# A change to a kernel

A Trainium2 kernel in raw Bass. Each change is traced through the code before it is run; then its result is given, and at the end why.

## The inputs

From the reference program:

~~~python
kernel_name = 'mk_gnn_preln_d4_gnn_r32_5a5eee'
~~~

The reference program's inputs, by name, type and shape:

~~~text
x: float32 [50000, 128]
src: int32 [50000]
dst: int32 [50000]
edge_weight: float32 [50000]
L0_gnn_W1: float32 [128, 128]
L0_gnn_b1: float32 [128]
L0_gnn_W2: float32 [128, 128]
L0_gnn_b2: float32 [128]
L1_gnn_W: float32 [128, 256]
L1_gnn_b: float32 [128]
L2_gnn_W_self1: float32 [128, 256]
L2_gnn_W_neigh1: float32 [128, 256]
L2_gnn_b1: float32 [256]
L2_gnn_W_self2: float32 [256, 128]
L2_gnn_W_neigh2: float32 [256, 128]
L2_gnn_b2: float32 [128]
L3_gnn_We1: float32 [257, 128]
L3_gnn_be1: float32 [128]
L3_gnn_We2: float32 [128, 128]
L3_gnn_be2: float32 [128]
L3_gnn_Wu1: float32 [256, 128]
L3_gnn_bu1: float32 [128]
L3_gnn_Wu2: float32 [128, 128]
L3_gnn_bu2: float32 [128]
L3_gnn_gamma: float32 [128]
L3_gnn_beta: float32 [128]
~~~

## The kernel

This version passes the check below. Parts that the changes do not touch are left out, as marked.

~~~python
from contextlib import ExitStack
import concourse.bass as bass
from concourse import mybir
F32 = mybir.dt.float32
F16 = mybir.dt.float16
I32 = mybir.dt.int32
ALU = mybir.AluOpType
ACT = mybir.ActivationFunctionType
ds = bass.ds
P = 128
NODES = 50000
EDGES = 50000
BLOCKS = 392
TILES = 392
NP = BLOCKS * P
PAD_NODE = NP - 1
FULL = NODES // P
# ... lines 18 to 23 stand in the diff
NLOADS = 24
TABW = [512, STEPS - 512, TILES]
Q4 = 4
BC = BLOCKS // Q4
GROUPS = BLOCKS // Q4
# ... lines 29 to 35 stand in the diff
assert STEPS % US == 0 and WINS == GROUPS and TILES == GC * GROUPS and FULL % Q4 == 2
class Chain:
    def __init__(self, eng, sem):
        self.eng, self.sem, self.done, self.i, self.k, self.per = eng, sem, 0, None, 0, 0
# ... lines 40 to 45 left out
    def link(self, ins):
        ins.then_inc(self.sem, 1)
        if self.i is None:
            self.done += 1
            self.eng.wait_ge(self.sem, self.done)
        else:
            self.k += 1
            self.eng.wait_ge(self.sem, self.i * self.per + (self.done - self.first * self.per + self.k))
def staggered(eng, parts, chain=None, links=0):
# ... lines 55 to 57 left out
        for lag, do in parts:
# ... lines 59 to 70 left out
        for lag, do in parts:
            if n - lag < GROUPS:
                do(*divmod(n - lag, 2))
def program(nc, a, out):
    with ExitStack() as ctx, ExitStack() as early:
        def sb(name, shape, dt=F32):
            return ctx.enter_context(nc.sbuf_tensor(name, shape, dt))
        def tmp(name, shape, dt=F32):
            return early.enter_context(nc.sbuf_tensor(name, shape, dt))
        def sem(name):
            return ctx.enter_context(nc.semaphore(name))
        def pair(name):
            return [sem(f"{name}{k}") for k in range(2)]
        def dram(name, shape, dt=F32):
            return nc.dram_tensor(name, shape, dt).ap()
        edges = dram("edges_by_block", [NP, 4], I32)
        tabs = [dram("table_a", [NP, P]), dram("table_b", [NP, P])]
        q_tab = dram("table_dst", [NP, P])
        states = {d: dram(f"state{d}", [GROUPS, P, W4]) for d in (2, 3, 4, 5)}
        h3_d = dram("h3_turned", [GROUPS, P, W4])
# ... lines 91 to 97 stand in the diff
            return t.rearrange("p (j d) -> p j d", j=Q4)
        def four(t):
            return t[:, :].rearrange("p (o d) -> p o d", o=1).broadcast_to([P, Q4, P])
        ident = sb("ident", [P, P])
        lane = sb("lane", [P, P])
        zero_h = sb("zero_h", [P, W4], F16)
# ... lines 104 to 111 stand in the diff
        w1 = sb("w1", [P, P]); w2 = sb("w2", [P, P]); wlT = sb("wlT", [P, 2, P])
        w31 = sb("w31", [P, 2, 2 * P])
        ws1, wn1 = w31[:, 0, :], w31[:, 1, :]
        w42 = sb("w42", [P, 2, 2, P])
        we1 = sb("we1", [P, 2, P])
        wu1 = sb("wu1", [P, 2, P]); wu2 = sb("wu2", [P, P])
        b1col = sb("b1col", [P, 2]); bu1col = sb("bu1col", [P, 1])
        b1bc = sb("b1bc", [P, P]); we1c = sb("we1c", [P, P])
        wm = sb("wm", [P, P]); cm = sb("cm", [1, P])
        b2bc = sb("b2bc", [P, P]); gam = sb("gam", [P, P]); bet = sb("bet", [P, P]); lbbc = sb("lbbc", [P, P])
        sb2bc = sb("sb2bc", [P, P]); be1bc = sb("be1bc", [P, P]); bu2bc = sb("bu2bc", [P, P])
        XB = sb("XB", [P, 2, W4]); Z = sb("Z", [P, 2, W4]); HO = sb("HO", [P, 2, W4]); HT = sb("HT", [P, 2, W4])
        T1 = sb("T1", [P, 2, W4]); T2 = sb("T2", [P, 2, W4])
# ... lines 125 to 143 left out
        dgT = tmp("dgT", [BC, W4])
        ge = tmp("ge", [BC, 512])
# ... lines 146 to 153 stand in the diff
        pack = [tmp(f"pack{k}", [P, CH, 4], I32) for k in range(2)]
        e_in = tmp("e_in", [BC, Q4, P * 4], I32); e_f = tmp("e_f", [BC, P]); e_dst = tmp("e_dst", [BC, Q4, P])
# ... lines 156 to 172 stand in the diff
        s_deg = sem("degrees_read"); s_cnt = sem("block_counts")
        s_cd = sem("count_diag"); s_cr = sem("count_rows"); s_pr = sem("precedence"); s_ro = sem("rank_sums")
        s_pm = sem("permutation"); s_dt = sem("degrees_turned"); s_dd = sem("degrees_turned_read"); s_dp = sem("degrees_permuted")
        s_dg = sem("degree_rank_order"); s_dgt = sem("degree_rows"); s_dgc = sem("degree_rows_read"); s_dr = sem("degree_rows_stored")
        s_tabm = sem("table_products"); s_tabr = sem("table_reads"); s_ge = sem("table_masks")
        s_diag = sem("diag_made"); s_base = sem("rank_bases"); s_rk = sem("rank_onehots")
        s_rank = sem("rank_products"); s_rr = sem("rank_reads"); s_pack = pair("rows_packed")
        s_scat = pair("rows_placed"); s_el = sem("sorted_loaded"); s_ec = sem("sorted_cast")
# ... lines 181 to 187 stand in the diff
        link_v = sem("vector_link")
        s_var = sem("variances_made"); s_sd = sem("deviations_made"); s_pre = sem("rows_prepared"); s_ho = sem("rows_normed"); s_tr = sem("rows_turned"); s_ht = sem("turned_copied")
        s_mm = sem("products_made"); s_t1 = sem("table_copied"); s_t2 = sem("state_added")
        s_mma = sem("hidden_products"); s_hid = sem("hidden_made"); s_z6 = sem("updated_normed"); s_nrm = sem("updated_scaled"); s_fin = sem("output_made")
        s_es = sem("edges_summed"); s_gl = sem("messages_made")
        in_ = pair("rows_loaded"); late = pair("late_loaded")
        st = pair("table_stored"); sv = pair("state_stored"); sh = pair("turned_stored"); sq = pair("dst_stored")
# ... lines 195 to 200 left out
        def at(d, w):
            return GROUPS * sum(ONE[w][:d])
        def turns(d, w, i=0):
            return i * TURN[w][min(d, 6)] + TURNS * sum(TURN[w][:d])
        def need(eng, s, value):
            if not isinstance(value, int) or value > 0:
                eng.wait_ge(s, value)
        def settled(eng, d):
            for what, sems in (("st", st), ("sv", sv), ("sh", sh), ("sq", sq)):
                for k in range(2):
                    need(eng, sems[k], turns(d + 1, what))
        why = "counts of edges and blocks bound every entry"
        def entries(eng, table, n, most):
            return [nc.s_assert_within(v, 0, most, skip_runtime_bounds_check_because=why) for v in
                    nc.values_load_multi_w_load_instructions(table, engines=[eng.engine], min_val=0, max_val=most,
                                                             skip_runtime_bounds_check_because=why)[1]]
# ... lines 217 to 222 stand in the diff
        @block.sync
        def _(sp):
# ... lines 225 to 287 left out
            def placed(d, table, buf, ready, done):
                def do(i, b):
                    g = 2 * i + b
                    sp.wait_ge(ready[0], g + (at(d, ready[1]) + 1))
                    stand(sp)
                    for j, r in enumerate(spots(g)):
                        sp.dma_start(table[ds(r, P), :], q(buf[:, b, :])[:, j, :]).then_inc(done[b], 16)
                return do
            def whole_rows(d, table, buf, ready, done):
                def do(i, b):
                    g = 2 * i + b
                    sp.wait_ge(ready[0], g + (at(d, ready[1]) + 1))
                    stand(sp)
                    sp.dma_start(table[g], buf[:, b, :]).then_inc(done[b], 16)
                return do
            def loaded(d, table, buf, free, done):
                def do(i, b):
                    g = 2 * i + b
                    need(sp, free[0], g + (at(d, free[1]) - 1))
                    stand(sp)
                    sp.dma_start(buf[:, b, :] if len(buf.shape) == 3 else buf[:, b, 0, :], table[g]).then_inc(done[b], 16)
                return do
# ... lines 310 to 319 stand in the diff
                        part = slice((j - 2) * (REST // 2), (j - 1) * (REST // 2))
                        sp.dma_start(q(XB[:, b, :])[part, 2, :], rest(2)[part]).then_inc(in_[b], 16)
# ... lines 322 to 339 stand in the diff
            sp.wait_ge(s_dr, 16)
            sp.wait_ge(win_done, 5 * WINS)
            sp.dma_start(tab_p[:, :, :], steps_d[:, :, :]).then_inc(s_steps, 16)
# ... lines 343 to 481 left out
        def _(act):
            def copy(dst_, src_):
                return nc.scalar.activation(dst_, src_, ACT.Copy)
            def normed(d, src_):
                def do(i, b):
                    g = 2 * i + b
                    act.wait_ge(s_pre, g + (at(d, "pre") + 1))
                    need(act, s_tr, g + (at(d, "tr") - 1))
                    if d == 3:
# ... lines 491 to 497 stand in the diff
                            last = nc.scalar.activation(q(HO[:, b, :])[:, j, :], cell, ACT.Relu, bias=BI[:, b, j:j + 1], scale=SC[:, b, j:j + 1])
                    last.then_inc(s_ho, 1)
                return do
            def deviations(d, free):
                def do(i, b):
                    g = 2 * i + b
                    act.wait_ge(s_var, g + (at(d, "var") + 1))
                    need(act, free[0], g + free[1] - 1)
                    stand(act)
                    nc.scalar.activation(SD[:, b, :], MV[:, b, :, 1], ACT.Sqrt, bias=epsc[:, 0:1]).then_inc(s_sd, 1)
                return do
            def turned(d):
                def do(i, b):
                    g = 2 * i + b
                    act.wait_ge(s_tr, g + (at(d, "tr") + 1))
                    if d in (4, 6):
                        need(act, s_mma, g + (at(d, "mma") - 1))
                    elif d != 3:
                        need(act, s_mm, g + (at(d, "mm") - 1))
# ... lines 517 to 523 stand in the diff
                    g = 2 * i + b
# ... lines 525 to 557 stand in the diff
                need(act, s_mm, g + (at(4, "mm") - 1))
                stand(act)
                nc.scalar.activation(H[:, b, 0, :], ps[4], ACT.Relu, bias=b1col[:, 0:1])
                nc.scalar.activation(H[:, b, 1, :], ps[5], ACT.Relu, bias=b1col[:, 1:2]).then_inc(s_hid, 1)
# ... lines 562 to 568 stand in the diff
                stand(act)
                nc.scalar.activation(ES[:, b, :], ES[:, b, :], ACT.Gelu).then_inc(s_gl, 1)
            def hidden6(i, b):
# ... lines 572 to 575 left out
                nc.scalar.activation(H[:, b, 1, :], ps[4], ACT.Gelu, bias=bu1col[:, 0:1]).then_inc(s_hid, 1)
            def normed6(i, b):
                g = 2 * i + b
                act.wait_ge(s_z6, g + 1)
# ... lines 580 to 588 left out
        def _(pe):
# ... lines 590 to 642 left out
            with pe.Fori(0, TILES // (2 * CH)) as i:
                for c in range(2 * CH):
                    bank = ps[4 + c % 2][:, 0:BLOCKS]
# ... lines 646 to 651 left out
            for kind in range(3):
# ... lines 653 to 655 left out
                for c in range(Q4):
                    pe.wait_ge(s_ge, n + 1)
                    n += 1
                    mm(ps[6 + kind % 2][:, 0:w], ones[0:BC, :], ge[:, 0:w], start=(c == 0), stop=(c == Q4 - 1)).then_inc(s_tabm, 1)
            def turn_rows(d, src_):
                def do(i, b):
                    g = 2 * i + b
                    if d in (4, 6):
                        pe.wait_ge(s_pre, g + (at(d, "pre") + 1))
                    else:
# ... lines 666 to 672 stand in the diff
                def do(i, b):
                    g = 2 * i + b
                    pe.wait_ge(s_ht, g + (at(d, "ht") + 1))
# ... lines 676 to 678 left out
                    for j in range(Q4):
# ... lines 680 to 682 left out
                        else:
                            half = ps[4 + 2 * b + j // 2][:, (j % 2) * 2 * P:(j % 2 + 1) * 2 * P]
# ... lines 685 to 688 left out
            for n in range(3 * Q4):
# ... lines 690 to 692 left out
                nc.tensor.transpose(ps[n % 2][:, 0:BC], e_f[:, :], ident[0:BC, 0:BC]).then_inc(s_et, 1)
            for c in range(Q4):
# ... lines 695 to 698 left out
                pe.wait_ge(s_sel, 2 * c + 2)
                for h, (lo, hi) in enumerate(((0, 512), (512, STEPS))):
# ... lines 701 to 709 stand in the diff
                        tab_p[0:1, ds(w, 1), :].rearrange("o w k -> o (w k)"), engines=[pe.engine], min_val=0, max_val=1 << 26,
# ... lines 711 to 720 stand in the diff
                        source = M[:, :, :].rearrange("p t d -> p (t d)")
                    else:
# ... lines 723 to 735 stand in the diff
                pe.wait_ge(in_[b], turns(4, "in", i) + 16)
                need(pe, s_hid, g + at(4, "hid"))
                for h in range(2):
                    mm(ps[4 + h], ws1[:, h * P:(h + 1) * P], Z[:, b, :], start=True, stop=False)
                    last = mm(ps[4 + h], wn1[:, h * P:(h + 1) * P], HT[:, b, :], start=False, stop=True)
                last.then_inc(s_mma, 1)
            def out4(i, b):
                g = 2 * i + b
                pe.wait_ge(s_hid, g + (at(4, "hid") + 1))
                need(pe, s_t1, g + at(4, "t1"))
                need(pe, s_t2, g + at(4, "t2"))
                for j in range(Q4):
                    half = ps[6 + j // 2][:, (j % 2) * 2 * P:(j % 2 + 1) * 2 * P]
# ... lines 749 to 756 stand in the diff
                pe.wait_ge(in_[b], turns(6, "in", i) + 32)
                need(pe, s_hid, g + at(6, "hid"))
                mm(ps[4], wu1[:, 0, :], H[:, b, 0, :], start=True, stop=False)
                mm(ps[4], wm[:, :], HT[:, b, :], start=False, stop=False)
                mm(ps[4], cm[:, :], RB[b], start=False, stop=True).then_inc(s_mma, 1)
            def out6(i, b):
                g = 2 * i + b
                pe.wait_ge(s_hid, g + (at(6, "hid") + 1))
# ... lines 765 to 772 left out
        def _(dve):
            v = nc.vector
            chain = Chain(dve, link_v)
# ... lines 776 to 908 left out
            by_win = lambda t: t.rearrange("o (w k) -> o w k", k=US)
            wide = lambda t: t.rearrange("o (w k) -> o w k", k=1).broadcast_to([1, WINS, US])
# ... lines 911 to 918 left out
            v.tensor_scalar(tab_t0[:, 0:WINS], by_win(t_i[:, :])[:, :, 0], 7, None, ALU.logical_shift_left)
            v.tensor_scalar(tab_p[:, :, 0:US], by_win(t_i[:, :]), RING - 1, 7, ALU.bitwise_and, ALU.logical_shift_left)
# ... lines 921 to 942 stand in the diff
                    last = v.bn_aggr(MV[:, b, j, :], ST[:, b, j, :])
                last.then_inc(s_var, 1)
            def coefficients(d, done, scale=None):
                def do(i, b):
                    g = 2 * i + b
                    dve.wait_ge(s_sd, g + (at(d, "sd") + 1))
                    if d == 6:
                        need(dve, s_nrm, g - 1)
                    else:
                        need(dve, s_ho, g + (at(d, "ho") - 1))
                    link(v.reciprocal(SC[:, b, :], SD[:, b, :]))
                    if scale is not None:
                        link(v.tensor_tensor(SC[:, b, :], SC[:, b, :], scale[:, ds(g * Q4, Q4)], ALU.mult))
                    v.scalar_tensor_tensor(BI[:, b, :], MV[:, b, :, 0], -1.0, SC[:, b, :], ALU.mult, ALU.mult).then_inc(done, 1)
                return do
            def pre0(i, b):
# ... lines 959 to 965 stand in the diff
            for n in range(3 * Q4):
                k, c = divmod(n, Q4)
                part = slice(c * BC, (c + 1) * BC)
# ... lines 969 to 977 left out
            for c in range(Q4):
# ... lines 979 to 983 left out
                v.tensor_scalar(sel[:, 1, :], b_row[0:BC, :], rho[:, c:c + 1], None, ALU.is_equal).then_inc(s_sel, 1)
            dve.wait_ge(s_selm, 2 * Q4)
            link(v.tensor_copy(dstrel[:, 0:512], ps[2][:, 0:512]))
            link(v.tensor_copy(dstrel[:, 512:STEPS], ps[3][:, 0:STEPS - 512]))
            dve.wait_ge(s_dr, 16)
# ... lines 989 to 995 stand in the diff
                    need(dve, win_done, w + (WINS * ph - 1))
                    lanes = lane[:, :].rearrange("p (o d) -> p o d", o=1).broadcast_to([P, US, P])
# ... lines 998 to 1034 stand in the diff
                    dve.wait_ge(in_[b], turns(d, "in", i) + TURN["in"][d])
                    if bias is not None:
                        link(v.tensor_tensor(q(XB[:, b, :]), q(XB[:, b, :]), four(bias), ALU.add))
                    summed(d - 1, g)
# ... lines 1039 to 1065 stand in the diff
                need(dve, s_tr, g + (at(4, "tr") - 1))
                by_row = rdr[:, ds(g * Q4, Q4)].rearrange("p (j o) -> p j o", o=1).broadcast_to([P, Q4, P])
                v.tensor_tensor(q(HO[:, b, :]), q(held(i, b)), by_row, ALU.mult).then_inc(s_pre, 1)
# ... lines 1069 to 1080 stand in the diff
                need(dve, est[b], i * 16)
                for j in range(GC):
                    last = v.scalar_tensor_tensor(q(ES[:, b, :])[:, j, :], we1c[:, :], ewT[:, ds(c * GC + j, 1)],
                                                  M[:, b * GC + j, :], ALU.mult, ALU.add)
                link(last)
                v.tensor_tensor(q(ES[:, b, :]), q(ES[:, b, :]), M[:, (2 + b) * GC:(3 + b) * GC, :], ALU.add).then_inc(s_es, 1)
            def pre6(i, b):
# ... lines 1088 to 1090 left out
                v.tensor_copy(T1[:, b, :], held(i, b)).then_inc(s_pre, 1)
            def updated(i, b):
                g = 2 * i + b
# ... lines 1094 to 1100 stand in the diff
                link(v.tensor_tensor(q(XB[:, b, :]), q(XB[:, b, :]), four(bet), ALU.add))
                dve.wait_ge(s_nrm, g + 1)
                need(dve, st[b], turns(6, "st", i))
# ... lines 1104 to 1110 stand in the diff
        "L3_gnn_Wu2", "L3_gnn_bu2", "L3_gnn_gamma", "L3_gnn_beta"]
def kernel(**inputs):
    import numpy as _np
# ... lines 1114 to 1125 left out
~~~

## The check

Each version is built for the chip and then run in the instruction-level simulator with its race detector on. The run must end, and the outputs must be finite and agree with the reference within bounds. A version can fail by a data race, a semaphore race, a deadlock, NaN or inf, wrong values, a read of memory that it has not written, or a refusal by the build. The simulator fills memory that was never written with NaN and refuses most reads of bytes that still belong to an earlier tile.

## Change 1, to the kernel above

~~~diff
--- before.py
+++ after.py
@@ -18,6 +18,7 @@
 REST = NODES - FULL * P
 STEPS = TILES + BLOCKS
 US = 8
+STEPW = 2 * US + 2
 WINS = STEPS // US
 CH = 7
 CHUNKS = TILES // CH
@@ -29,7 +30,7 @@
 TURNS = GROUPS // 2
 RING = 32
 GC = 4
-AGR = 54
+AGR = 52
 W4 = Q4 * P
 EPS = 1e-5
 LEADE = 7
@@ -91,7 +92,7 @@
         h5_d = dram("h5_turned", [GROUPS, P, W4])
         e_d = dram("messages", [(TILES + US) * P, P])
         deg_row = dram("deg_row", [BLOCKS, P])
-        steps_d = dram("message_steps", [1, WINS, 16], I32)
+        steps_d = dram("message_steps", [1, WINS, STEPW], I32)
         def rows(t, g):
             return t.rearrange("(g j p) d -> g p j d", j=Q4, p=P)[g]
         def q(t):
@@ -104,8 +105,8 @@
         srcT = sb("srcT", [P, TILES], I32); dstT = sb("dstT", [P, TILES], I32); ewT = sb("ewT", [P, TILES])
         dstrel = sb("dstrel", [P, STEPS])
         nsr = sb("nsr", [P, BLOCKS]); ndr = sb("ndr", [P, BLOCKS]); rdr = sb("rdr", [P, BLOCKS])
-        tab_p = sb("tab_p", [1, WINS, 16], I32)
-        tab_a0 = sb("tab_a0", [1, WINS + 2], I32); tab_a12 = sb("tab_a12", [1, WINS, 4], I32)
+        tab_p = sb("tab_p", [1, WINS, STEPW], I32)
+        tab_a = sb("tab_a", [1, WINS, 4], I32)
         tab_w = sb("tab_w", [1, GROUPS + 6], I32); tab_s = sb("tab_s", [1, BLOCKS], I32); tab_t0 = sb("tab_t0", [1, WINS + 2], I32)
         six = [sb(f"six{k}", [P, 8 * GC], I32) for k in range(2)]
         dix = [sb(f"dix{k}", [P, 8 * GC], I32) for k in range(2)]
@@ -146,8 +147,9 @@
         b_row = tmp("b_row", [P, STEPS]); t_bc = tmp("t_bc", [BC, STEPS]); t_cl = tmp("t_cl", [1, STEPS])
         ls_row = tmp("ls_row", [1, TILES]); ls_i = tmp("ls_i", [1, TILES], I32)
         t_i = tmp("t_i", [1, STEPS], I32); b_i = tmp("b_i", [1, STEPS], I32)
-        bb_i = tmp("bb_i", [1, WINS], I32); b4_i = tmp("b4_i", [1, WINS], I32); t16 = tmp("t16", [1, WINS], I32)
-        b4_f = tmp("b4_f", [1, WINS]); g_f = tmp("g_f", [1, WINS]); gk = tmp("gk", [1, 3, WINS]); gw = tmp("gw", [1, 3, WINS])
+        bb_i = tmp("bb_i", [1, WINS], I32); b12_i = tmp("b12_i", [1, STEPS], I32); t16 = tmp("t16", [1, WINS], I32)
+        b12_f = tmp("b12_f", [1, STEPS]); g_f = tmp("g_f", [1, WINS]); gk = tmp("gk", [1, 3, WINS]); gw = tmp("gw", [1, 3, WINS])
+        g3_i = tmp("g3_i", [1, 3, WINS], I32); g3_f = tmp("g3_f", [1, 3, WINS]); moved = tmp("moved", [1, WINS]); spare = tmp("spare", [1, WINS]); fresh = tmp("fresh", [1, 2, WINS])
         p_f = tmp("p_f", [1, STEPS]); m_f = tmp("m_f", [1, STEPS])
         posf = tmp("posf", [P, 2 * CH])
         pos_i = [tmp(f"pos_i{k}", [P, CH], I32) for k in range(2)]
@@ -156,17 +158,16 @@
         sel = tmp("sel", [BC, 2, STEPS])
         wl = tmp("wl", [P, 2 * P]); we2 = tmp("we2", [P, P]); we2T = tmp("we2T", [P, P]); be2col = tmp("be2col", [P, 1])
         ones = tmp("ones", [P, P]); zero = tmp("zero", [P, P])
-        iota_f = tmp("iota_f", [P, STEPS]); nsrc = tmp("nsrc", [P, BLOCKS]); mhalf = tmp("mhalf", [P, BLOCKS]); tab_q = tmp("tab_q", [1, WINS, 16], I32)
+        iota_f = tmp("iota_f", [P, STEPS]); nsrc = tmp("nsrc", [P, BLOCKS]); mhalf = tmp("mhalf", [P, BLOCKS]); tab_q = tmp("tab_q", [1, WINS, STEPW], I32)
         early.close()
         AG = sb("AG", [P, AGR * W4])
         M = sb("M", [P, RING, P]); OH = sb("OH", [P, 2 * US, P])
         H = sb("H", [P, 2, 2, W4])
         ES = sb("ES", [P, 2, W4])
         RB = [w42[0:1, :, :, :].rearrange("p h k d -> p (h k d)"), w31[0:1, :, :].rearrange("p h d -> p (h d)")]
-        pw = ctx.enter_context(nc.psum_tensor("pw", [P, 3 * W4], F32))
-        pt = ctx.enter_context(nc.psum_tensor("pt", [P, W4], F32))
-        pm = ctx.enter_context(nc.psum_tensor("pm", [P, 4 * W4], F32))
-        ps = [pw[:, 0:W4], pw[:, W4:2 * W4], pw[:, 2 * W4:3 * W4], pt[:, :]] + [pm[:, k * W4:(k + 1) * W4] for k in range(4)]
+        banks = ctx.enter_context(nc.psum_tensor("banks", [P, 8 * W4], F32))
+        ps = [banks[:, k * W4:(k + 1) * W4] for k in range(8)]
+        pt = ps[3]
         s_clamp = sem("degrees_clamped"); s_pow = sem("norms_made"); s_const = sem("consts_made"); s_cv = sem("consts_cast"); s_load = sem("edges_loaded")
         s_pad = sem("padding_set"); s_w = sem("weights_loaded")
         s_oh = sem("hist_onehots"); s_hist = sem("hist_columns")
@@ -181,7 +182,7 @@
         s_et = sem("sorted_turned"); s_er = sem("sorted_read"); s_sel = sem("tile_masks"); s_selm = sem("tile_products")
         s_rel = sem("walk_ready"); s_wt = sem("weights_turned"); s_ezero = sem("message_tail_zeroed"); s_tq = sem("message_steps_stored"); s_steps = sem("message_steps_loaded")
         tiles_ready = sem("tiles_ready"); win_done = sem("windows_done"); oh_ready = sem("onehots_ready")
-        ev_dve = sem("carry_added"); ev_act = sem("sums_copied")
+        ev_act = sem("sums_copied")
         chunk_in = [sem(f"chunk_gathered{k}") for k in range(RING // GC)]
         idx_own = sem("indices_copied")
         paced = sem("paced")
@@ -217,6 +218,12 @@
         def held(i, b):
             k = i % (AGR // 2)
             return AG[:, ds(k * (2 * W4) + b * W4, W4)]
+        def Z4(i, b):
+            k = i % 2
+            return H[:, :, :, :].rearrange("p k b d -> p (k b d)")[:, ds(k * (2 * W4) + b * W4, W4)]
+        def half_of(d, b, k):
+            lo = 6 if d == 4 else 4 + 2 * b
+            return banks[:, lo * W4:(lo + 2) * W4].rearrange("p (j k d) -> p j k d", j=Q4, k=2)[:, :, k, :]
         block = ctx.enter_context(nc.Block())
         def stand(eng):
             eng.sem_inc(paced, 1)
@@ -310,10 +317,10 @@
             def kept(d, what, sems):
                 for k in range(2):
                     sp.wait_ge(sems[k], turns(d + 1, what))
-            staggered(sp, [(1, placed(1, tabs[1], T1, (s_t1, "t1"), st))])
+            staggered(sp, [(5, placed(1, tabs[1], T1, (s_t1, "t1"), st))])
             def load2(i, b):
                 g = 2 * i + b
-                need(sp, s_pre, g + (at(2, "pre") - 1))
+                need(sp, s_var, g + (at(2, "var") - 1))
                 stand(sp)
                 for j, r in enumerate(spots(g)):
                     if isinstance(g, int) and g == GROUPS - 1 and j >= 2:
@@ -322,18 +329,17 @@
                         continue
                     r = nc.s_assert_within(r, 0, (FULL - 1) * P, skip_runtime_bounds_check_because="the last two ranks are the last two blocks")
                     sp.dma_start(q(XB[:, b, :])[:, j, :], a["x"][ds(r, P), :]).then_inc(in_[b], 16)
-            staggered(sp, [(1, load2), (4, placed(2, tabs[0], T1, (s_t1, "t1"), st)), (4, whole_rows(2, states[2], T2, (s_t2, "t2"), sv))])
+            staggered(sp, [(6, placed(2, tabs[0], T1, (s_t1, "t1"), st)), (6, whole_rows(2, states[2], T2, (s_t2, "t2"), sv)), (1, load2)])
             kept(2, "sv", sv)
-            staggered(sp, [(1, loaded(3, states[2], XB, (s_pre, "pre"), in_)), (3, placed(3, tabs[1], HO, (s_ho, "ho"), st)),
-                           (3, whole_rows(3, states[3], Z, (s_pre, "pre"), sv)), (3, whole_rows(3, h3_d, HT, (s_ht, "ht"), sh))])
+            staggered(sp, [(4, whole_rows(3, h3_d, HT, (s_ht, "ht"), sh)), (3, whole_rows(3, states[3], Z, (s_var, "var"), sv)), (3, placed(3, tabs[1], HO, (s_ho, "ho"), st)),
+                           (0, loaded(3, states[2], XB, (s_var, "var"), in_))])
             kept(3, "sv", sv)
             kept(3, "sh", sh)
             staggered(sp, [(1, loaded(4, h3_d, Z, (s_mma, "mma"), in_)), (5, placed(4, tabs[0], T1, (s_t1, "t1"), st)),
                            (5, whole_rows(4, states[4], T2, (s_t2, "t2"), sv)), (3, loaded(4, states[3], XB, (s_t2, "t2"), late))])
             kept(4, "sv", sv)
-            staggered(sp, [(1, loaded(5, states[4], XB, (s_pre, "pre"), in_)), (3, whole_rows(5, states[5], Z, (s_pre, "pre"), sv)),
-                           (3, whole_rows(5, h5_d, HT, (s_ht, "ht"), sh)),
-                           (4, placed(5, tabs[1], T1, (s_t1, "t1"), st)), (4, placed(5, q_tab, T2, (s_t2, "t2"), sq))])
+            staggered(sp, [(4, whole_rows(5, h5_d, HT, (s_ht, "ht"), sh)), (5, placed(5, tabs[1], T1, (s_t1, "t1"), st)), (5, placed(5, q_tab, T2, (s_t2, "t2"), sq)),
+                           (3, whole_rows(5, states[5], Z, (s_var, "var"), sv)), (0, loaded(5, states[4], XB, (s_var, "var"), in_))])
             kept(5, "sv", sv)
             kept(5, "sh", sh)
             sp.wait_ge(s_ezero, 16)
@@ -491,7 +497,7 @@
                         need(act, st[b], turns(3, "st", i))
                     stand(act)
                     for j in range(Q4):
-                        cell = q(src_[:, b, :])[:, j, :]
+                        cell = q(Z4(i, b) if d == 2 else src_[:, b, :])[:, j, :]
                         if d == 1:
                             last = nc.scalar.activation(q(HO[:, b, :])[:, j, :], cell, ACT.Relu, bias=0.0, scale=nsr[:, ds(g * Q4 + j, 1)])
                         else:
@@ -517,7 +523,7 @@
                     if d in (3, 5):
                         need(act, sh[b], turns(d, "sh", i))
                     stand(act)
-                    copy(HT[:, b, :], pt[:, :]).then_inc(s_ht, 1)
+                    copy(HT[:, b, :], pt).then_inc(s_ht, 1)
                 return do
             def product(d):
                 def do(i, b):
@@ -525,33 +531,30 @@
                     act.wait_ge(s_mm, g + (at(d, "mm") + 1))
                     need(act, st[b], turns(d, "st", i))
                     stand(act)
-                    if d < 2:
-                        bank = q(ps[4 + 2 * b])
-                    else:
-                        bank = pm[:, 2 * W4:4 * W4] if d == 4 else pm[:, 2 * b * W4:2 * (b + 1) * W4]
-                        bank = bank.rearrange("p (j k d) -> p j k d", j=Q4, k=2)[:, :, 0, :]
+                    bank = q(ps[4 + 2 * b]) if d < 2 else half_of(d, b, 0)
                     copy(q(T1[:, b, :]), bank).then_inc(s_t1, 1)
                 return do
             def sums(ph):
                 def do(i, b):
                     w = 2 * i + b
-                    spot = entries(act, tab_a12[0:1, ds(w, 1), 0:2].rearrange("o w k -> o (w k)"), 2, (AGR - 1) * W4)
+                    spot = entries(act, tab_a[0:1, ds(w, 1), :].rearrange("o w k -> o (w k)"), 4, (AGR - 1) * W4)
+                    spot[0:2] = [nc.s_assert_within(x, 0, 2 * W4, skip_runtime_bounds_check_because=why) for x in spot[0:2]]
                     act.wait_ge(win_done, w + (WINS * ph + 1))
-                    need(act, s_pre, w + (at(ph + 1, "pre") - 1))
+                    need(act, s_pre, w + (at(ph + 1, "pre") - 2))
                     need(act, ev_act, w + WINS * ph)
                     stand(act)
-                    copy(AG[:, ds(spot[0], W4)], ps[1])
-                    copy(AG[:, ds(spot[1], W4)], ps[2]).then_inc(ev_act, 1)
+                    copy(AG[:, ds(spot[2], W4)], banks[:, ds(spot[0], W4)])
+                    copy(AG[:, ds(spot[3], W4)], banks[:, ds(spot[1], W4)]).then_inc(ev_act, 1)
                 return do
             staggered(act, [(2, product(0)), (1, turned(0)), (0, deviations(0, (s_pre, 0))), (0, normed(0, XB))])
             act.wait_ge(s_rel, 1)
             act.wait_ge(s_tq, 17)
             settled(act, 0)
-            staggered(act, [(2, normed(1, Z)), (0, sums(0)), (3, product(1)), (2, turned(1))])
+            staggered(act, [(5, product(1)), (4, turned(1)), (3, normed(1, Z)), (0, sums(0))])
             settled(act, 1)
-            staggered(act, [(2, deviations(2, (s_pre, at(2, "pre")))), (2, normed(2, Z)), (0, sums(1)), (3, product(2)), (2, turned(2))])
+            staggered(act, [(5, product(2)), (4, turned(2)), (3, normed(2, None)), (0, sums(1)), (2, deviations(2, (s_pre, at(2, "pre"))))])
             settled(act, 2)
-            staggered(act, [(2, deviations(3, (s_pre, at(3, "pre")))), (2, normed(3, Z)), (0, sums(2)), (2, turned(3))])
+            staggered(act, [(4, turned(3)), (3, normed(3, Z)), (0, sums(2)), (2, deviations(3, (s_pre, at(3, "pre"))))])
             def hidden4(i, b):
                 g = 2 * i + b
                 act.wait_ge(s_mma, g + (at(4, "mma") + 1))
@@ -562,7 +565,7 @@
             settled(act, 3)
             staggered(act, [(0, sums(3)), (4, product(4)), (2, turned(4)), (3, hidden4)])
             settled(act, 4)
-            staggered(act, [(2, deviations(5, (s_pre, at(5, "pre")))), (2, normed(5, Z)), (0, sums(4)), (3, product(5)), (2, turned(5))])
+            staggered(act, [(5, product(5)), (4, turned(5)), (3, normed(5, Z)), (0, sums(4)), (2, deviations(5, (s_pre, at(5, "pre"))))])
             def messages(i, b):
                 c = 2 * i + b
                 act.wait_ge(s_es, c + 1)
@@ -666,7 +669,7 @@
                         pe.wait_ge(s_ho, g + (at(d, "ho") + 1))
                     need(pe, s_ht, g + at(d, "ht"))
                     for j in range(Q4):
-                        last = nc.tensor.transpose(q(pt[:, :])[:, j, :], q(src_[:, b, :])[:, j, :], ident[:, :])
+                        last = nc.tensor.transpose(q(pt)[:, j, :], q(src_[:, b, :])[:, j, :], ident[:, :])
                     last.then_inc(s_tr, 1)
                 return do
             def products(d, w):
@@ -701,9 +704,14 @@
                     last = mm(ps[2 + h][:, 0:hi - lo], nblk[:, c, :], sel[:, 1, lo:hi], start=False, stop=(c == Q4 - 1))
                 last.then_inc(s_selm, 1)
             pe.wait_ge(s_rel, 1)
-            def walk(ph):
+            def walk(ph, unused=None):
                 if ph == 5:
                     pe.wait_ge(s_steps, 16)
+                need(pe, ev_act, WINS * ph)
+                need(pe, s_t1, at(ph + 1, "t1"))
+                need(pe, s_t2, at(ph + 1, "t2"))
+                for k in range(3):
+                    mm(ps[k], zero_h[:, 0:P], zero_h[:, :], start=True, stop=False, skip_group_check=True)
                 def do(i, b):
                     w = 2 * i + b
                     v = nc.values_load_multi_w_load_instructions(
@@ -711,10 +719,12 @@
                         skip_runtime_bounds_check_because=why)[1]
                     rows_at = [nc.s_assert_within(x, 0, (RING - 1) * P if ph < 5 else (US - 1) * P, skip_runtime_bounds_check_because=why) for x in v[0:8]]
                     sums_at = [nc.s_assert_within(x, 0, 11 * P, skip_runtime_bounds_check_because=why) for x in list(v[8:15]) + [v[15] & 2047]]
-                    need(pe, ev_dve, w + WINS * ph)
+                    fresh_at = [nc.s_assert_within(x, 0, 7 * W4, skip_runtime_bounds_check_because=why) for x in v[16:18]]
                     need(pe, ev_act, w + WINS * ph)
-                    for k in range(3):
-                        mm(ps[k], zero_h[:, 0:P], zero_h[:, :], start=True, stop=False, skip_group_check=True)
+                    if unused is not None:
+                        unused(i, b)
+                    for k in range(2):
+                        mm(banks[:, ds(fresh_at[k], W4)], zero_h[:, 0:P], zero_h[:, :], start=True, stop=False, skip_group_check=True)
                     pe.wait_ge(oh_ready, w + (WINS * ph + 1))
                     if ph < 5:
                         pe.wait_ge(tiles_ready, ((v[15] >> 16) & 511) + (TILES * ph + 1))
@@ -723,13 +733,21 @@
                         pe.wait_ge(etl[b], i * 16 + 16)
                         source = M[:, (2 + b) * US:(3 + b) * US, :].rearrange("p t d -> p (t d)")
                     for k in range(US):
-                        last = mm(pw[:, ds(sums_at[k], P)], OH[:, b * US + k, :], source[:, ds(rows_at[k], P)],
+                        last = mm(banks[:, ds(sums_at[k], P)], OH[:, b * US + k, :], source[:, ds(rows_at[k], P)],
                                   start=False, stop=False, skip_group_check=True)
                     last.then_inc(win_done, 1)
                 return do
-            staggered(pe, [(0, walk(0)), (3, products(1, w2[:, :])), (2, turn_rows(1, HO))])
-            staggered(pe, [(0, walk(1)), (3, products(2, wlT[:, :, :].rearrange("p k d -> p (k d)"))), (2, turn_rows(2, HO))])
-            staggered(pe, [(0, walk(2)), (2, turn_rows(3, HO))])
+            def copied(d, lag):
+                def do(i, b):
+                    w = 2 * i + b
+                    if not isinstance(w, int) or w >= lag:
+                        need(pe, s_t1, w + (at(d, "t1") + 1 - lag))
+                        if d != 1:
+                            need(pe, s_t2, w + (at(d, "t2") + 1 - lag))
+                return do
+            staggered(pe, [(0, walk(0, copied(1, 6))), (4, products(1, w2[:, :])), (3, turn_rows(1, HO))])
+            staggered(pe, [(0, walk(1, copied(2, 6))), (4, products(2, wlT[:, :, :].rearrange("p k d -> p (k d)"))), (3, turn_rows(2, HO))])
+            staggered(pe, [(0, walk(2)), (3, turn_rows(3, HO))])
             def hidden4(i, b):
                 g = 2 * i + b
                 pe.wait_ge(s_ht, g + (at(4, "ht") + 1))
@@ -749,8 +767,8 @@
                     for h in range(2):
                         last = mm(half, q(H[:, b, h, :])[:, j, :], w42[:, h, :, :].rearrange("p k d -> p (k d)"), start=(h == 0), stop=(h == 1))
                 last.then_inc(s_mm, 1)
-            staggered(pe, [(0, walk(3)), (4, out4), (2, turn_rows(4, HO)), (3, hidden4)])
-            staggered(pe, [(0, walk(4)), (3, products(5, we1[:, :, :].rearrange("p k d -> p (k d)"))), (2, turn_rows(5, HO))])
+            staggered(pe, [(0, walk(3, copied(4, 5))), (4, out4), (2, turn_rows(4, HO)), (3, hidden4)])
+            staggered(pe, [(0, walk(4, copied(5, 6))), (4, products(5, we1[:, :, :].rearrange("p k d -> p (k d)"))), (3, turn_rows(5, HO))])
             def hidden6(i, b):
                 g = 2 * i + b
                 pe.wait_ge(s_ht, g + (at(6, "ht") + 1))
@@ -921,22 +939,40 @@
             v.tensor_scalar(tab_q[:, :, 0:US], by_win(m_f[:, :]), float(P), None, ALU.mult)
             v.tensor_scalar(t16[:, :], by_win(t_i[:, :])[:, :, US - 1], 16, None, ALU.logical_shift_left)
             v.tensor_copy(g_f[:, :], bb_i[:, :])
-            link(v.tensor_scalar(b4_i[:, :], bb_i[:, :], 2, None, ALU.logical_shift_left))
-            link(v.tensor_copy(b4_f[:, :], b4_i[:, :]))
-            link(v.tensor_tensor(by_win(p_f[:, :]), by_win(b_row[0:1, :]), wide(b4_f[:, :]), ALU.subtract))
+            link(v.tensor_scalar(b12_i[:, :], b_row[0:1, :], 171.0, None, ALU.mult))
+            link(v.tensor_scalar(b12_i[:, :], b12_i[:, :], 11, None, ALU.logical_shift_right))
+            link(v.tensor_copy(b12_f[:, :], b12_i[:, :]))
+            link(v.scalar_tensor_tensor(p_f[:, :], b12_f[:, :], -12.0, b_row[0:1, :], ALU.mult, ALU.add))
             v.tensor_scalar(tab_q[:, :, US:2 * US], by_win(p_f[:, :]), float(P), None, ALU.mult)
             link(v.tensor_scalar(tab_p[:, :, US:2 * US], by_win(p_f[:, :]), float(P), None, ALU.mult))
             link(v.tensor_tensor(tab_p[:, :, 2 * US - 1], tab_p[:, :, 2 * US - 1], t16[:, :], ALU.bitwise_or))
             for k in range(3):
                 link(v.tensor_scalar(gk[:, k, :], g_f[:, :], float(k), None, ALU.add))
-                link(v.tensor_scalar(gw[:, k, :], gk[:, k, :], float(AGR), float(-AGR), ALU.is_ge, ALU.mult))
-                link(v.tensor_tensor(gk[:, k, :], gk[:, k, :], gw[:, k, :], ALU.add))
-            v.tensor_scalar(tab_a0[:, 0:WINS], gk[:, 0, :], float(W4), None, ALU.mult)
+            link(v.tensor_scalar(g3_i[:, :, :], gk[:, :, :], 171.0, None, ALU.mult))
+            link(v.tensor_scalar(g3_i[:, :, :], g3_i[:, :, :], 9, None, ALU.logical_shift_right))
+            link(v.tensor_copy(g3_f[:, :, :], g3_i[:, :, :]))
+            link(v.scalar_tensor_tensor(g3_f[:, :, :], g3_f[:, :, :], -3.0, gk[:, :, :], ALU.mult, ALU.add))
+            link(v.tensor_scalar(gw[:, :, :], gk[:, :, :], float(AGR), float(-AGR), ALU.is_ge, ALU.mult))
+            link(v.tensor_tensor(gk[:, :, :], gk[:, :, :], gw[:, :, :], ALU.add))
             for k in range(2):
-                v.tensor_scalar(tab_a12[:, :, k], gk[:, 1 + k, :], float(W4), None, ALU.mult)
+                v.tensor_scalar(tab_a[:, :, k], g3_f[:, k, :], float(W4), None, ALU.mult)
+                v.tensor_scalar(tab_a[:, :, 2 + k], gk[:, k, :], float(W4), None, ALU.mult)
+            v.memset(moved[:, 0:1], 0.0)
+            v.tensor_tensor(moved[:, 1:WINS], g_f[:, 1:WINS], g_f[:, 0:WINS - 1], ALU.subtract)
+            by_two = lambda t: t.rearrange("o (w k) -> o w k", k=2)
+            v.memset(by_two(spare[:, :])[:, :, 0], 4.0)
+            link(v.memset(by_two(spare[:, :])[:, :, 1], 6.0))
+            for tab, fixed in ((tab_p, False), (tab_q, True)):
+                if fixed:
+                    link(v.memset(spare[:, :], 6.0))
+                for k in range(2):
+                    link(v.tensor_tensor(fresh[:, k, :], g3_f[:, 2 - k, :], spare[:, :], ALU.subtract))
+                    link(v.scalar_tensor_tensor(fresh[:, k, :], moved[:, :], float(k + 1), fresh[:, k, :], ALU.is_ge, ALU.mult))
+                    link(v.tensor_tensor(fresh[:, k, :], fresh[:, k, :], spare[:, :], ALU.add))
+                    link(v.tensor_scalar(tab[:, :, 2 * US + k], fresh[:, k, :], float(W4), None, ALU.mult))
             def spread(d, b, src_):
                 for j in range(Q4):
-                    last = v.bn_stats(ST[:, b, j, :], q(src_[:, b, :])[:, j, :])
+                    last = v.bn_stats(ST[:, b, j, :], q(src_)[:, j, :])
                 link(last)
                 stand(dve)
                 for j in range(Q4):
@@ -959,7 +995,7 @@
                 g = 2 * i + b
                 dve.wait_ge(in_[b], turns(0, "in", i) + 32)
                 need(dve, s_pre, g - 1)
-                spread(0, b, XB)
+                spread(0, b, XB[:, b, :])
             dve.wait_ge(s_pow, 3)
             staggered(dve, [(1, coefficients(0, s_pre, nsrc)), (0, pre0)], chain, 3)
             dve.wait_ge(s_el, 64)
@@ -989,7 +1025,6 @@
             link(v.memset(dstrel[:, STEPS - 1:STEPS], -1.0))
             dve.sem_inc(s_rel, 1)
             dve.wait_ge(s_tq, 17)
-            link(v.memset(AG[:, 0:W4], 0.0))
             def onehots(ph):
                 def do(i, b):
                     w = 2 * i + b
@@ -998,37 +1033,23 @@
                     ids = dstrel[:, ds(w * US, US)].rearrange("p (s o) -> p s o", o=1).broadcast_to([P, US, P])
                     v.tensor_tensor(OH[:, b * US:(b + 1) * US, :], lanes, ids, ALU.is_equal).then_inc(oh_ready, 1)
                 return do
-            def carry(ph):
-                def do(i, b):
-                    w = 2 * i + b
-                    spot = entries(dve, tab_a0[0:1, ds(w, 1)], 1, (AGR - 1) * W4)[0]
-                    dve.wait_ge(win_done, w + (WINS * ph + 1))
-                    need(dve, ev_act, w + WINS * ph)
-                    need(dve, ev_dve, w + WINS * ph)
-                    cell = AG[:, ds(spot, W4)]
-                    v.tensor_tensor(cell, cell, ps[0], ALU.add).then_inc(ev_dve, 1)
-                return do
             def summed(ph, g):
                 full_ = min(g + 2, WINS) if isinstance(g, int) else g + 2
                 dve.wait_ge(ev_act, full_ + WINS * ph)
-                dve.wait_ge(ev_dve, full_ + WINS * ph)
-            def scaled(i, b, col, other):
+            def scaled(i, b, col, other, into):
                 g = 2 * i + b
                 sums_at = held(i, b)
                 for j in range(Q4):
-                    last = v.scalar_tensor_tensor(q(Z[:, b, :])[:, j, :], q(sums_at)[:, j, :], col[:, ds(g * Q4 + j, 1)],
+                    last = v.scalar_tensor_tensor(q(into)[:, j, :], q(sums_at)[:, j, :], col[:, ds(g * Q4 + j, 1)],
                                                   other(j), ALU.mult, ALU.add)
                 return last
-            def begin(ph):
-                if ph:
-                    link(v.memset(AG[:, 0:W4], 0.0))
             def pre1(i, b):
                 g = 2 * i + b
                 summed(0, g)
                 need(dve, s_ho, g + (at(1, "ho") - 1))
-                scaled(i, b, ndr, lambda j: b1bc[:, :]).then_inc(s_pre, 1)
+                scaled(i, b, ndr, lambda j: b1bc[:, :], Z[:, b, :]).then_inc(s_pre, 1)
             settled(dve, 0)
-            staggered(dve, [(2, carry(0)), (0, onehots(0)), (3, pre1)])
+            staggered(dve, [(0, onehots(0)), (3, pre1)])
             def pre(d, col, bias):
                 def do(i, b):
                     g = 2 * i + b
@@ -1039,27 +1060,22 @@
                     need(dve, s_ho, g + (at(d, "ho") - 1))
                     if d in (3, 5):
                         need(dve, sv[b], turns(d, "sv", i))
-                    link(scaled(i, b, col, lambda j: q(XB[:, b, :])[:, j, :]))
-                    spread(d, b, Z)
-                return do
-            def upper_half(d, b):
-                bank = pm[:, 2 * W4:4 * W4] if d == 4 else pm[:, 2 * b * W4:2 * (b + 1) * W4]
-                return bank.rearrange("p (j k d) -> p j k d", j=Q4, k=2)[:, :, 1, :]
+                    into = Z4(i, b) if d == 2 else Z[:, b, :]
+                    link(scaled(i, b, col, lambda j: q(XB[:, b, :])[:, j, :], into))
+                    spread(d, b, into)
+                return do
             def added(d, other, done, what):
                 def do(i, b):
                     g = 2 * i + b
                     dve.wait_ge(s_t1, g + (at(d, "t1") + 1))
                     need(dve, done[b], turns(d, what, i))
-                    v.tensor_tensor(q(T2[:, b, :]), upper_half(d, b), other(b), ALU.add).then_inc(s_t2, 1)
+                    v.tensor_tensor(q(T2[:, b, :]), half_of(d, b, 1), other(i, b), ALU.add).then_inc(s_t2, 1)
                 return do
             settled(dve, 1)
-            begin(1)
-            staggered(dve, [(4, coefficients(2, s_pre)), (2, carry(1)), (0, onehots(1)), (5, added(2, lambda b: q(Z[:, b, :]), sv, "sv")), (3, pre(2, ndr, b2bc))], chain, 4)
+            staggered(dve, [(0, onehots(1)), (4, coefficients(2, s_pre)), (6, added(2, lambda i, b: q(Z4(i, b)), sv, "sv")), (3, pre(2, ndr, b2bc))], chain, 4)
             settled(dve, 2)
-            begin(2)
-            staggered(dve, [(4, coefficients(3, s_pre)), (2, carry(2)), (0, onehots(2)), (3, pre(3, rdr, lbbc))], chain, 4)
+            staggered(dve, [(0, onehots(2)), (4, coefficients(3, s_pre)), (3, pre(3, rdr, lbbc))], chain, 4)
             settled(dve, 3)
-            begin(3)
             def pre4(i, b):
                 g = 2 * i + b
                 summed(3, g)
@@ -1069,12 +1085,10 @@
             def based4(i, b):
                 dve.wait_ge(late[b], turns(4, "late", i) + 16)
                 link(v.tensor_tensor(q(XB[:, b, :]), q(XB[:, b, :]), four(sb2bc), ALU.add))
-            staggered(dve, [(2, carry(3)), (0, onehots(3)), (6, added(4, lambda b: q(XB[:, b, :]), sv, "sv")), (3, pre4), (5, based4)], chain, 1)
+            staggered(dve, [(0, onehots(3)), (3, pre4), (5, added(4, lambda i, b: q(XB[:, b, :]), sv, "sv")), (4, based4)], chain, 1)
             settled(dve, 4)
-            begin(4)
-            staggered(dve, [(4, coefficients(5, s_pre)), (2, carry(4)), (0, onehots(4)), (5, added(5, lambda b: four(be1bc), sq, "sq")), (3, pre(5, rdr, None))], chain, 3)
+            staggered(dve, [(0, onehots(4)), (4, coefficients(5, s_pre)), (6, added(5, lambda i, b: four(be1bc), sq, "sq")), (3, pre(5, rdr, None))], chain, 3)
             settled(dve, 5)
-            begin(5)
             def edges6(i, b):
                 c = 2 * i + b
                 dve.wait_ge(tiles_ready, c * GC + (TILES * 5 + GC))
@@ -1094,7 +1108,7 @@
                 dve.wait_ge(s_mm, g + (at(6, "mm") + 1))
                 need(dve, s_nrm, g - 1)
                 link(v.tensor_tensor(q(Z[:, b, :]), q(ps[5]), four(bu2bc), ALU.add))
-                spread(6, b, Z)
+                spread(6, b, Z[:, b, :])
             def final(i, b):
                 g = 2 * i + b
                 dve.wait_ge(late[b], turns(6, "late", i) + 16)
@@ -1104,7 +1118,7 @@
                 link(v.tensor_tensor(q(T2[:, b, :]), q(HO[:, b, :]), four(gam), ALU.mult))
                 v.tensor_tensor(T2[:, b, :], T2[:, b, :], XB[:, b, :], ALU.add).then_inc(s_fin, 1)
             L = LEADE
-            staggered(dve, [(L + 5, coefficients(6, s_z6)), (L, carry(5)), (L + 4, updated), (L + 5, final), (L - 2, onehots(5)), (L + 1, pre6), (0, edges6)], chain, 6)
+            staggered(dve, [(L + 5, coefficients(6, s_z6)), (L + 4, updated), (L + 5, final), (L - 2, onehots(5)), (L + 1, pre6), (0, edges6)], chain, 6)
 _INS = ["x", "src", "dst", "edge_weight", "L0_gnn_W1", "L0_gnn_b1", "L0_gnn_W2", "L0_gnn_b2", "L1_gnn_W",
         "L1_gnn_b", "L2_gnn_W_self1", "L2_gnn_W_neigh1", "L2_gnn_b1", "L2_gnn_W_self2", "L2_gnn_W_neigh2",
         "L2_gnn_b2", "L3_gnn_We1", "L3_gnn_be1", "L3_gnn_We2", "L3_gnn_be2", "L3_gnn_Wu1", "L3_gnn_bu1",
~~~

### Trace

1. Hunks in order.
- Constants: STEPW = 18, AGR 54 to 52. `steps_d`, `tab_p` and `tab_q` go from 16 to 18 columns; `tab_a0` and `tab_a12` become `tab_a`.
- Early scratch: `b12_*`, `g3_*`, `moved`, `spare`, `fresh`. PSUM becomes one tensor `banks` of 8 banks, with `ps[k]` a slice and `pt` bank 3. `ev_dve` is removed.
- Helpers: `Z4` lies in `H`; `half_of` names banks 6-7 for d == 4, else 4+2b and 5+2b.
- SP: part orders and lags; loads wait on `s_var` for d = 2, 3, 5.
- ACT: `sums` copies two banks at register offsets; its `s_pre` slack goes from 1 to 2; new orders and lags.
- PE: banks 0-2 are cleared once per phase, then two register-chosen banks per window; `copied` waits are added; lags become 4 and 3.
- DVE: tables are built mod 12 and mod 3; `carry`, `begin` and the AG memsets go; lags change.

2. Bank arithmetic. `b*171 >> 11` for b = 391: 66861/2048 = 32.6, giving 32 and 391-384 = 7. For b = 383: 65493/2048 = 31.98, giving 31 and remainder 11. `g*171 >> 9` for g = 99: 16929/512 = 33; for g = 98: 32. Both are right, and block offset (b mod 12)*128 falls in bank (b//4) mod 3. The largest offset is 11*128 = 1408, which `v[15] & 2047` keeps.

3. Does a window leave a group uncopied? A step advances b by at most one, as STEPS = TILES + BLOCKS suggests; the line building `b_row` is left out. From b = 4B+3, seven advances reach 4B+10, so base+2 can be started but not finished. ACT copies base and base+1, and the next base is at most base+2. `moved` is thus 0, 1 or 2. With 1, bank of base+2 is fresh; with 2, base+1 too, as `float(k + 1)` and `g3_f[:, 2 - k, :]` select. The removed carry is replaced by PSUM accumulation across windows.

4. AG ring of 52. ACT at window w waits for `s_pre` of w-2, so groups up to w-3 are read. Writing base+1 needs group base-51 read: base <= w+48. At w = 48 the base is at most 384//4 = 96; at w = 49 it is 391//4 = 97, one below the bound's 97. Equality holds in both cases, so the ring fits. Slots for 98 and 99 are 46 and 47, within one subtraction.

5. Which banks does the extra clear hit when nothing moved? `v.memset(by_two(spare[:, :])[:, :, 0], 4.0)` and `... 1], 6.0)`: in `tab_p`, even windows name bank 4 and odd windows bank 6. `tab_q` names 6 always, and is the message table for phase 5. The clear, `mm(banks[:, ds(fresh_at[k], W4)], zero_h..., start=True`, overwrites the whole bank with zeros, per the Trainium skill's PSUM page on `first_mm`. It is a real write, so each spare needs its previous reader finished.

6. Phases 0, 1 and 4. PE order at n is walk(n), products(n-4), turn_rows(n-3). At walk(w) the newest products are for w-5, of other parity; same parity is w-6. `copied(d, 6)` waits for `s_t1` at w-5, hence groups up to w-6 copied, and for `s_t2` likewise when d != 1. Check w = 6: it waits for count 1, group 0. The read halves in banks 4+2b are closed by `need(pe, s_t1, w + (at(d, "t1") + 1 - lag))` and, when d != 1, by the like wait on `s_t2`. Phase 2 has no products, and its start waits for all earlier `s_t1` and `s_t2`.

7. Cycles in phase 1? walk(w) needs added(w-6), which DVE does at n = w after onehots(w) and coefficients(w-4). The latter needs ACT deviations(w-4) at ACT n = w-2, after sums(w-2), hence walk(w-2). No return to walk(w). ACT product(n-5) needs PE products from PE n-1; turned(n-4) needs PE n-1 as well. No cycle shows.

8. Phase 3. PE list is `[(0, walk(3, copied(4, 5))), (4, out4), (2, turn_rows(4, HO)), (3, hidden4)]`. out4 writes `ps[6 + j // 2]`. At odd w, bank 6 holds out4(w-5), and `copied(4, 5)` waits for `s_t1` and `s_t2` at w-4, so group w-5 is read. Bank 6 closes.
Bank 4 is different: PE hidden4 writes `mm(ps[4 + h], ws1...)`, banks 4 and 5, and ACT reads with `nc.scalar.activation(H[:, b, 0, :], ps[4], ACT.Relu...)`. Is that read ordered before the even-window clear of bank 4?

9. Take w = 4. At PE n = 3, hidden4(0) fills bank 4 and increments `s_mma`. At n = 4 walk(4) runs first. Its waits before the clear: `need(pe, ev_act, w + WINS * ph)`, count 4 in the phase, that is sums(3). `copied(4, 5)` is skipped at integer 4, or if symbolic waits for `at(4, "t1")`, already met. Then both spare clears can go to bank 4.
ACT order at n = 3 is sums(3), product (none), turned(1), hidden4(0). So `ev_act` = 4 precedes hidden4(0) on ACT, and `s_hid` for group 0 has not been waited on by PE; out4(0), which waits for it, comes after walk(4).

10. Middle trip, w = 50. PE hidden4(46) was issued at n = 49. walk(50) waits for sums(49), for product(45) by `s_t1`, and for added(45) by `s_t2`. ACT at n = 49 runs sums(49), product(45), turned(47), hidden4(46): the read of bank 4 is last. `added` on DVE waits only for `s_t1` and `sv`; nothing in it depends on hidden4(46). PE's own `need(pe, s_hid, g + at(4, "hid"))` in hidden4(46) covers group 45 only, and out4(45) covers 45. `s_ht` in turn_rows(47) covers turned(46), before that hidden read. `oh_ready` and `tiles_ready` are waited on after the clears.

11. Could a table entry avoid bank 4? With k = 1 the spare is used unless the base moved by 2, and with k = 0 when it did not move. 98 windows cover 98 groups, so the average move is one, and to avoid bank 4 every time each even window would have to move by 2. Likely most even windows clear bank 4. PE writes land in issue order, but ACT's read is on another engine. The Trainium skill's PSUM page says TensorE writing and ScalarE reading one bank × quadrant at once is a `PSUM_COLLISION`; here nothing orders them, and a late read also returns zeros.

12. Remaining places. Phase 5 names bank 6, while hidden6 uses 4 and output reads `ps[5]`; no clash. PE writes to banks 0-2 in window w follow the copies of window w-1 by `ev_act`. Persistent SBUF: AG falls 4096 bytes per partition and the tables rise 784; the early scratch total cannot be formed. `Z4` takes `H` in phase 1, whose hidden users come in phases 3 and 5.

13. Forecast. Bank arithmetic, AG ring and product banks close. The one open access is the even-window clear of bank 4 in phase 3 against ACT's `ps[4]` read of group w-4, present on every schedule as a missing order. A race report should come before any output comparison.

Verdict before the run: it fails with a data race (chance of passing: 9 in 100).

### Result

The version failed with a data race.

~~~text
PsumBankConflict: PSUM bank conflict (core 0): Activation READ(banks) and the earlier PE WRITE(banks) both use PSUM bank 4, partitions 0-31, and nothing orders them: the earlier instruction is PE instruction #7813 and engine Activation is only synchronized with PE instructions through #7811.
Prior Instruction I-17260 :  PE Matmult out=[dt.float32@banks_set:R[PE_tmp_17258][[4096, 128], [1, 512]]] in=[dt.float16@zero_h_set:[[512, 128], [1, 512]], dt.float16@zero_h_set:[[512, 128], [1, 128]]] start_tensor_calc=True stop_tensor_calc=False tile_size=(128, 128) tile_position=(0, 0) 
Current Instruction I-10943 : ACT Activation out=[dt.float32@H_set:[[2048, 128], [1, 512]]] in=[dt.float32@banks_set+2048:[[4096, 128], [1, 512]], dt.float32@b1col_set:[[2, 128], [1, 1]], 1, 0] func=ActivationFunctionType.Relu 
~~~

## Trying a fix

Steps 8 to 10 found this fault. The ACT read at `banks_set+2048` is `ps[4]`, and the output at the start of `H_set` means b = 0, an even group. PE #7813, with both inputs `zero_h_set`, is a spare clear of bank 4; ACT is ordered only through #7811. `walk(3)` must wait for `s_hid` of group w-4.

~~~diff
--- before.py
+++ after.py
@@ -741,4 +741,6 @@
                 def do(i, b):
                     w = 2 * i + b
+                    if d == 4:
+                        need(pe, s_hid, w + (at(4, "hid") - 3))
                     if not isinstance(w, int) or w >= lag:
                         need(pe, s_t1, w + (at(d, "t1") + 1 - lag))
~~~

At w = 4 the wait asks for one increment of `s_hid`, group 0, and in general for group w-4, the newest that PE has put in bank 4. It stands outside the `w >= lag` guard, which would skip w = 4. ACT reaches that increment at n = w-1, needing only PE work through n = w-1, so no cycle closes. The remaining risk is a fault in the rest of phase 3 and in phases 4 and 5, which the run had not reached. Chance of passing: 82 in 100.

The patched version passed the check.

The pass confirms that the missing order on bank 4 was the fault and that phases 4 and 5 hold in the simulator (not run on a chip). The patch cures it, giving up the overlap of `walk(w)` with the ReLUs of group w-4, in odd windows too, where the spare is bank 6. "must wait" is too strong: a table for phase 3 whose spare is bank 6 in every window would also remove the fault, since `copied(4, 5)` covers the readers of bank 6. `tab_q` as it stands would not serve: its row columns come from `m_f` and not from the `RING - 1` positions, and its last sum column lacks the `t16` count on which `tiles_ready` is waited. The group counts behind the patch also rest on the left-out `ONE` table and the left-out lines of `staggered`.

## Why change 1 failed

The deciding rule is in the message and in the Trainium skill's PSUM page: TensorE and ScalarE on one bank × quadrant need ordering, whatever bytes they touch. Before the change `walk(3)` cleared banks 0 to 2, which `hidden4` never reads, so these ReLUs needed no wait in `walk`. A chip could collide, or read zeros from the clear (not run).

The trace in hindsight. Steps 8 to 11 decided it, and they hold. Step 12 is wrong where it says "the tables rise 784": `tab_p` grows 2 * 98 * 4 = 784 bytes, but `tab_a0` (100 * 4 = 400) disappears while `tab_a12` and `tab_a` are equal in size, so the net is 384. Step 4 is wrong where it calls 97 "one below the bound's 97": at w = 49 the bound is 49 + 48 = 97, so it is met with equality, as the step's next sentence says, and the ring still fits. Step 11 leaned on an estimate, since the `b_row` values are left out; the result settles that a clear did reach bank 4. Step 3 also rested on the left-out `b_row` line. The patched version leaves the tables, AG ring and lags as they were, so its simulator pass supports steps 2, 4, 6 and 7, though only for the checked inputs.

To carry over. When a change adds a PSUM write to a bank that other code uses, even a dummy write, list every access of that bank by other engines in each phase where the write runs. Check that each is ordered before or after the write, and that the write destroys no data still to be read.
